# A change to a kernel

A Trainium2 kernel in Tile. Each change is traced through the code before it is run; then its result is given, and at the end why.

## The reference

~~~python
import numpy as np
import jax
import jax.numpy as jnp
def _softmax(x, axis=-1):
    return jax.nn.softmax(x, axis=axis)
def _gelu(x):
    return jax.nn.gelu(x, approximate=True)
def _silu(x):
    return jax.nn.silu(x)
def _sigmoid(x):
    return jax.nn.sigmoid(x)
def _layernorm(x, axis=-1, eps=1e-05):
    m = jnp.mean(x, axis=axis, keepdims=True)
    v = jnp.var(x, axis=axis, keepdims=True)
    return (x - m) / jnp.sqrt(v + eps)
def _scatter_add(tgt, idx, src, axis=0):
    return tgt.at[idx].add(src)
def _segment_sum(src, seg, n):
    return jax.ops.segment_sum(src, seg, n)
kernel_name = 'mk_adaln_d1_jaxref_r8_7e6d00'
def setup_inputs(seed: int=0):
    np.random.seed(seed)
    _w = jnp.asarray
    def _L0_attn_setup():
        import jax, jax.numpy as jnp
        import numpy as np
        B, S, D = (8, 256, 128)
        EPS = 1e-07
        def _loc_weights(steps):
            idx = jnp.arange(steps)
            location = jnp.abs(idx[None, :] - idx[:, None]).astype(jnp.float32)
            lw = 1.0 / (location + EPS) * (location != 0).astype(jnp.float32)
            return lw
        key = jax.random.key(seed)
        kx, kw = jax.random.split(key)
        x = jax.random.normal(kx, (B, S, D), dtype=jnp.float32)
        limit = float(np.sqrt(6.0 / (D + D)))
        W = jax.random.uniform(kw, (D, D), dtype=jnp.float32, minval=-limit, maxval=limit)
        b = jnp.zeros((D,), dtype=jnp.float32)
        return {'x': x, 'W': W, 'b': b}
    _L0_attn_in = _L0_attn_setup()
    def _L0_ffn_setup():
        import jax, jax.numpy as jnp
        import numpy as np
        D_MODEL, D_FF, N_EXPERTS, TOP_K = (128, 512, 8, 2)
        BATCH, SEQ = (2, 256)
        key = jax.random.key(seed)
        ks = jax.random.split(key, 10)
        s = 0.02
        return {'x': jax.random.normal(ks[0], (BATCH, SEQ, D_MODEL), jnp.float32), 'Wg': jax.random.normal(ks[1], (D_MODEL, N_EXPERTS), jnp.float32) * s, 'W1': jax.random.normal(ks[2], (N_EXPERTS, D_MODEL, D_FF), jnp.float32) * s, 'b1': jnp.zeros((N_EXPERTS, D_FF), jnp.float32), 'W2': jax.random.normal(ks[3], (N_EXPERTS, D_FF, D_MODEL), jnp.float32) * s, 'b2': jnp.zeros((N_EXPERTS, D_MODEL), jnp.float32), 'Ws1': jax.random.normal(ks[4], (D_MODEL, D_FF), jnp.float32) * s, 'bs1': jnp.zeros((D_FF,), jnp.float32), 'Ws2': jax.random.normal(ks[5], (D_FF, D_MODEL), jnp.float32) * s, 'bs2': jnp.zeros((D_MODEL,), jnp.float32)}
    _L0_ffn_in = _L0_ffn_setup()
    _L0_c = _w((lambda *s: np.random.randn(*s).astype(np.float32) * 0.05)(8, 128))
    _L0_wmod = _w((lambda *s: np.random.randn(*s).astype(np.float32) * 0.05)(128, 6 * 128) * 128 ** (-0.5))
    _d = {'L0_attn_x': _L0_attn_in['x'], 'L0_attn_W': _L0_attn_in['W'], 'L0_attn_b': _L0_attn_in['b'], 'L0_ffn_Wg': _L0_ffn_in['Wg'], 'L0_ffn_W1': _L0_ffn_in['W1'], 'L0_ffn_b1': _L0_ffn_in['b1'], 'L0_ffn_W2': _L0_ffn_in['W2'], 'L0_ffn_b2': _L0_ffn_in['b2'], 'L0_ffn_Ws1': _L0_ffn_in['Ws1'], 'L0_ffn_bs1': _L0_ffn_in['bs1'], 'L0_ffn_Ws2': _L0_ffn_in['Ws2'], 'L0_ffn_bs2': _L0_ffn_in['bs2'], 'L0_c': _L0_c, 'L0_wmod': _L0_wmod}
    _x0 = _d['L0_attn_x']
    _d['L0_attn_x'] = jax.random.normal(jax.random.fold_in(jax.random.key(seed), 1), (8, 1024, 128), dtype=_x0.dtype)
    del _x0
    return _d
def reference(L0_attn_x, L0_attn_W, L0_attn_b, L0_ffn_Wg, L0_ffn_W1, L0_ffn_b1, L0_ffn_W2, L0_ffn_b2, L0_ffn_Ws1, L0_ffn_bs1, L0_ffn_Ws2, L0_ffn_bs2, L0_c, L0_wmod):
    def _L0_attn_ref(x, W, b):
        import jax, jax.numpy as jnp
        import numpy as np
        B, S, D = (8, 256, 128)
        EPS = 1e-07
        def _loc_weights(steps):
            idx = jnp.arange(steps)
            location = jnp.abs(idx[None, :] - idx[:, None]).astype(jnp.float32)
            lw = 1.0 / (location + EPS) * (location != 0).astype(jnp.float32)
            return lw
        steps = x.shape[1]
        x_tran = jnp.matmul(x, W) + b
        weights = jnp.einsum('bsd,btd->bst', x_tran, x)
        lw = _loc_weights(steps)
        weights = jnp.exp(jnp.tanh(weights * lw))
        off_diag = 1.0 - jnp.eye(steps, dtype=weights.dtype)
        weights = weights * off_diag
        weights = weights / (jnp.sum(weights, axis=-1, keepdims=True) + EPS)
        return jnp.matmul(weights, x)
    def _L0_ffn_ref(x, Wg, W1, b1, W2, b2, Ws1, bs1, Ws2, bs2):
        import jax, jax.numpy as jnp
        import numpy as np
        D_MODEL, D_FF, N_EXPERTS, TOP_K = (128, 512, 8, 2)
        BATCH, SEQ = (2, 256)
        B, S, D = x.shape
        xf = x.reshape(B * S, D)
        T = B * S
        logits = xf @ Wg
        top_vals, top_idx = jax.lax.top_k(logits, TOP_K)
        top_w = jax.nn.softmax(top_vals, axis=-1)
        combine = jnp.zeros((T, N_EXPERTS), x.dtype).at[jnp.arange(T)[:, None], top_idx].add(top_w)
        h = jax.nn.relu(jnp.einsum('td,edf->tef', xf, W1) + b1)
        sparse = jnp.einsum('te,tef,efd->td', combine, h, W2)
        sparse = sparse + combine @ b2
        shared = jax.nn.relu(xf @ Ws1 + bs1) @ Ws2 + bs2
        out = sparse + shared
        return out.reshape(B, S, D)
    x = L0_attn_x
    mod = (_silu(L0_c) @ L0_wmod).reshape(L0_c.shape[0], 6, 1, -1)
    sa, ca, ga, sb, cb, gb = (mod[:, 0], mod[:, 1], mod[:, 2], mod[:, 3], mod[:, 4], mod[:, 5])
    ga = (2 * (ga >= 0) - 1) * jnp.maximum(jnp.abs(ga), 0.25)
    gb = (2 * (gb >= 0) - 1) * jnp.maximum(jnp.abs(gb), 0.25)
    h = _layernorm(x, axis=-1) * (1 + ca) + sa
    x = x + ga * _L0_attn_ref(h, L0_attn_W, L0_attn_b)
    h = _layernorm(x, axis=-1) * (1 + cb) + sb
    x = x + gb * _L0_ffn_ref(h, L0_ffn_Wg, L0_ffn_W1, L0_ffn_b1, L0_ffn_W2, L0_ffn_b2, L0_ffn_Ws1, L0_ffn_bs1, L0_ffn_Ws2, L0_ffn_bs2)
    return x
_drawn_inputs = setup_inputs
def setup_inputs(seed=0):
    import zlib
    import numpy as np
    out = dict(_drawn_inputs(seed))
    spreads = {'L0_attn_b': (0.0, 0.8),
     'L0_ffn_b1': (0.0, 0.8),
     'L0_ffn_b2': (0.0, 0.462),
     'L0_ffn_bs1': (0.0, 0.8),
     'L0_ffn_bs2': (0.0, 0.336)}
    factors = {'L0_attn_W': 8.0,
     'L0_ffn_Wg': 2.872,
     'L0_ffn_W1': 5.207,
     'L0_ffn_W2': 4.073,
     'L0_ffn_Ws1': 3.706,
     'L0_ffn_Ws2': 2.849}
    for name, (base, spread) in spreads.items():
        noise = np.random.default_rng([zlib.crc32(name.encode()), seed]).standard_normal(out[name].shape)
        drawn = base * np.exp(spread * noise) if base else spread * noise
        out[name] = jnp.asarray(drawn.astype(out[name].dtype))
    for name, factor in factors.items():
        out[name] = (out[name] * factor).astype(out[name].dtype)
    return out
~~~

## The kernel

This version passes the check below.

~~~python
from contextlib import ExitStack
import concourse.bass as bass
import concourse.tile as tile
from concourse import mybir
from concourse.masks import make_identity
from concourse._compat import with_exitstack
F32 = mybir.dt.float32
F32R = mybir.dt.float32r
BF16 = mybir.dt.bfloat16
I32 = mybir.dt.int32
AF = mybir.ActivationFunctionType
ALU = mybir.AluOpType
AX = mybir.AxisListType
PSUM = bass.MemoryType.PSUM
DRAM = bass.MemoryType.DRAM
LN_EPS = 1e-5
ATT_EPS = 1e-7
FLOOR = 0.25
LOWEST = -3.0e38
MAGIC = 0x5F3759DF
NOWHERE = 1 << 20
@with_exitstack
def kernel_body(
    ctx: ExitStack,
    tc: tile.TileContext,
    x: bass.AP,
    W: bass.AP,
    b_attn: bass.AP,
    Wg: bass.AP,
    W1: bass.AP,
    b1: bass.AP,
    W2: bass.AP,
    b2: bass.AP,
    Ws1: bass.AP,
    bs1: bass.AP,
    Ws2: bass.AP,
    bs2: bass.AP,
    c: bass.AP,
    wmod: bass.AP,
    out: bass.AP,
):
    nc = tc.nc
    B, S, D = x.shape
    E, _, DFF = W1.shape
    P = 128
    K = 2
    assert D == P
    NB = S // P
    H = 512
    NH = S // H
    HB = H // P
    FC = DFF // P
    G = 256
    GB = G // P
    NTOK = B * S
    CAP = NTOK + G
    NT = (NTOK * K + E * (G - 1)) // G
    R = D + 2
    NROW = E * CAP + G
    O_B1, O_W2 = 2 * DFF, 2 * DFF + FC
    O_B2 = O_W2 + FC * D
    WR = O_B2 + D
    PE, POOL = mybir.EngineType.PE, mybir.EngineType.Pool
    const = ctx.enter_context(tc.tile_pool(name="const", bufs=1))
    p1 = ctx.enter_context(tc.tile_pool(name="p1", bufs=1))
    p2 = ctx.enter_context(tc.tile_pool(name="p2", bufs=2))
    p3 = ctx.enter_context(tc.tile_pool(name="p3", bufs=3))
    p4 = ctx.enter_context(tc.tile_pool(name="p4", bufs=4))
    p8 = ctx.enter_context(tc.tile_pool(name="p8", bufs=8))
    small = ctx.enter_context(tc.tile_pool(name="small", bufs=2))
    dram = ctx.enter_context(tc.tile_pool(name="dram", bufs=1, space=DRAM))
    ps_mm = ctx.enter_context(tc.tile_pool(name="ps_mm", bufs=3, space=PSUM))
    ps_av = ctx.enter_context(tc.tile_pool(name="ps_av", bufs=3, space=PSUM))
    ps_tp = ctx.enter_context(tc.tile_pool(name="ps_tp", bufs=2, space=PSUM))
    def bank_mm(name: str):
        return ps_mm.tile([P, H], F32, tag="mm", name=name)
    def bank_av(name: str):
        return ps_av.tile([P, H], F32, tag="av", name=name)
    def bank_tp(name: str):
        return ps_tp.tile([P, H], F32, tag="tp", name=name)
    rows_d = dram.tile([NROW, R], F32, name="rows_d")
    res_d = dram.tile([NTOK * K, D], F32, name="res_d")
    wblk_d = dram.tile([E * P, WR], F32, name="wblk_d")
    mod_d = dram.tile([B, 6 * D], F32, name="mod_d")
    lw1_d = dram.tile([2 * S], F32, name="lw1_d")
    lwx_d = dram.tile([P * 2 * S], F32, name="lwx_d")
    wblk_v = wblk_d.rearrange("(e p) c -> e p c", p=P)
    NV = E * FC + FC + 1 + B
    R_BS1, R_BA, R_C = E * FC, E * FC + FC, E * FC + FC + 1
    vrows = const.tile([NV, P], F32, name="vrows")
    nc.scalar.dma_start(vrows[R_C:NV, :], c)
    nc.scalar.dma_start(vrows[0:R_BS1, :], b1.rearrange("e (f p) -> (e f) p", p=P))
    nc.scalar.dma_start(vrows[R_BS1:R_BA, :], bs1.rearrange("(f p) -> f p", p=P))
    nc.scalar.dma_start(vrows[R_BA:R_C, :], b_attn.rearrange("(o p) -> o p", o=1))
    x1s = [const.tile([P, NB, D], F32, name=f"x1_{b}") for b in range(B)]
    def load_x(b: int):
        nc.sync.dma_start(x1s[b], x[b].rearrange("(n p) d -> p n d", p=P))
    load_x(0)
    wmod_sb = p4.tile([P, 6 * D], F32, tag="wt", name="wmod_sb")
    nc.sync.dma_start(wmod_sb, wmod)
    W_sb = p4.tile([P, D], F32, tag="sh", name="W_sb")
    nc.scalar.dma_start(W_sb, W)
    ident = const.tile([P, P], F32, name="ident")
    make_identity(nc, ident)
    offdiag = const.tile([P, P], F32, name="offdiag")
    nc.gpsimd.memset(offdiag, 1.0)
    nc.gpsimd.affine_select(
        out=offdiag,
        in_=offdiag,
        compare_op=ALU.not_equal,
        fill=0.0,
        base=0,
        pattern=[[-1, P]],
        channel_multiplier=1,
    )
    LOFF = S - P
    LN = LOFF + S
    LW = 2 * S
    LC = LW // P
    off_i = p4.tile([P, LC], I32, tag="sh", name="off_i")
    nc.gpsimd.iota(off_i, pattern=[[1, LC]], base=-S, channel_multiplier=LC)
    off = p4.tile([P, LC], F32, tag="sh", name="off")
    lw1 = p4.tile([P, LC], F32, tag="sh", name="lw1")
    nc.vector.tensor_copy(off, off_i)
    nc.vector.scalar_tensor_tensor(off, off, -1.0, off, op0=ALU.mult, op1=ALU.max)
    nc.vector.tensor_scalar_add(lw1, off, ATT_EPS)
    nc.vector.reciprocal(lw1, lw1)
    nc.vector.scalar_tensor_tensor(lw1, off, 0.0, lw1, op0=ALU.not_equal, op1=ALU.mult)
    nc.scalar.dma_start(lw1_d.rearrange("(p c) -> p c", c=LC), lw1)
    nc.scalar.dma_start(
        lwx_d.rearrange("(p w) -> p w", w=LW), lw1_d.partition_broadcast(P)
    )
    lw = const.tile([P, LN], F32, name="lw")
    nc.scalar.dma_start(
        lw,
        lwx_d[P : P + P * (LW - 1)].rearrange("(p w) -> p w", w=LW - 1)[:, 0:LN],
    )
    pcol = bank_tp("pcol")
    nc.tensor.transpose(pcol[:, :NV], vrows, ident[:NV, :NV])
    cols = const.tile([P, NV], F32, name="cols")
    nc.vector.tensor_copy(cols, pcol[:, :NV])
    siluT = const.tile([P, B], F32, name="siluT")
    nc.scalar.activation(siluT, cols[:, R_C:NV], AF.Exp, scale=-1.0)
    nc.vector.tensor_scalar_add(siluT, siluT, 1.0)
    nc.vector.reciprocal(siluT, siluT)
    nc.vector.tensor_mul(siluT, siluT, cols[:, R_C:NV])
    def floored(g, sgn):
        nc.vector.tensor_scalar(sgn, g, 0.0, 2.0, op0=ALU.is_ge, op1=ALU.mult)
        nc.vector.tensor_scalar_add(sgn, sgn, -1.0)
        nc.vector.scalar_tensor_tensor(g, g, -1.0, g, op0=ALU.mult, op1=ALU.max)
        nc.vector.scalar_tensor_tensor(g, g, FLOOR, sgn, op0=ALU.max, op1=ALU.mult)
    sbc = p4.tile([P, P], F32, tag="sh", name="sbc")
    nc.vector.tensor_copy(sbc, siluT[:, 0:1].to_broadcast([P, P]))
    pm0 = bank_tp("pm0")[:, : 2 * D]
    nc.tensor.matmul(pm0, sbc, wmod_sb[:, 0 : 2 * D], start=True, stop=True)
    mod0 = p4.tile([P, 2, D], F32, tag="sh", name="mod0")
    nc.vector.tensor_copy(mod0[:, 0, :], pm0[:, 0:D])
    nc.vector.tensor_scalar_add(mod0[:, 1, :], pm0[:, D : 2 * D], 1.0)
    mrow = p3.tile([B, 6, D], F32, tag="hid", name="mrow")
    for j in range(2):
        pm = bank_tp(f"pm_{j}")
        nc.tensor.matmul(
            pm[:B, : 3 * D],
            siluT,
            wmod_sb[:, 3 * j * D : 3 * (j + 1) * D],
            start=True,
            stop=True,
        )
        nc.vector.tensor_copy(
            mrow[:, 3 * j : 3 * (j + 1), :].rearrange("b j d -> b (j d)"),
            pm[:B, : 3 * D],
        )
    msgn = p4.tile([B, D], F32, tag="sh", name="msgn")
    for j in (1, 4):
        nc.vector.tensor_scalar_add(mrow[:, j, :], mrow[:, j, :], 1.0)
    for j in (2, 5):
        floored(mrow[:, j, :], msgn)
    nc.sync.dma_start(mod_d, mrow.rearrange("b j d -> b (j d)"))
    mods = {}
    def load_mod(b: int):
        t = p2.tile([P, 5, D], F32, tag="mod", name=f"mod_{b}")
        nc.sync.dma_start(
            t.rearrange("p j d -> p (j d)"), mod_d[b, 0 : 5 * D].partition_broadcast(P)
        )
        mods[b] = t
    load_mod(0)
    gb = const.tile([P, B, D], F32, name="gb")
    nc.sync.dma_start(gb, mod_d[:, 5 * D : 6 * D].partition_broadcast(P))
    def split(hi, lo, src):
        nc.scalar.copy(hi, src)
        nc.vector.tensor_sub(lo, src, hi.bitcast(F32))
    W_hi = const.tile([P, D], F32R, name="W_hi")
    W_lo = const.tile([P, D], F32R, name="W_lo")
    split(W_hi, W_lo, W_sb)
    def normalize(dst, src, kind: str, name: str):
        st = small.tile([P, NB, nc.vector.BN_STATS_DIM], F32, tag=f"st{kind}", name=f"st_{name}")
        mv = small.tile([P, NB, nc.vector.BN_AGGR_DIM], F32, tag=f"mv{kind}", name=f"mv_{name}")
        for i in range(NB):
            nc.vector.bn_stats(st[:, i, :], src[:, i, :])
            nc.vector.bn_aggr(mv[:, i, :], st[:, i, :])
        v = small.tile([P, NB], F32, tag=f"v{kind}", name=f"v_{name}")
        nc.vector.tensor_scalar_add(v, mv[:, :, 1], LN_EPS)
        y = small.tile([P, NB], F32, tag=f"y{kind}", name=f"y_{name}")
        a = small.tile([P, NB], F32, tag=f"a{kind}", name=f"a_{name}")
        yi, vi = y.bitcast(I32), v.bitcast(I32)
        nc.vector.tensor_scalar(yi, vi, 1, None, op0=ALU.arith_shift_right)
        nc.vector.tensor_scalar(yi, yi, -1, MAGIC, op0=ALU.mult, op1=ALU.add)
        for _ in range(3):
            nc.vector.tensor_mul(a, y, y)
            nc.vector.scalar_tensor_tensor(a, a, -0.5, v, op0=ALU.mult, op1=ALU.mult)
            nc.vector.scalar_tensor_tensor(y, a, 1.5, y, op0=ALU.add, op1=ALU.mult)
        nc.vector.scalar_tensor_tensor(
            a, mv[:, :, 0], -1.0, y, op0=ALU.mult, op1=ALU.mult
        )
        for i in range(NB):
            nc.scalar.activation(
                dst[:, i, :],
                src[:, i, :],
                AF.Identity,
                bias=a[:, i : i + 1],
                scale=y[:, i : i + 1],
            )
    def transposed(hi, lo, src, name: str):
        n = hi.shape[-1] // P
        for g in range(0, n, HB):
            m = min(HB, n - g)
            pt = bank_tp(f"pt_{name}_{g}")
            for i in range(m):
                nc.tensor.transpose(pt[:, i * P : (i + 1) * P], src(g + i), ident)
            part = slice(g * P, (g + m) * P)
            split(hi[:, part], lo[:, part], pt[:, : m * P])
    def product3(acc, a_hi, a_lo, b_hi, b_lo):
        nc.tensor.matmul(acc, a_hi, b_hi, start=True, stop=False)
        nc.tensor.matmul(acc, a_hi, b_lo, start=False, stop=False)
        nc.tensor.matmul(acc, a_lo, b_hi, start=False, stop=True)
    hs, hTs, qTs, pavs, wts, openers = {}, {}, {}, {}, {}, {}
    QB = 3
    def norm1(b: int):
        mod = mods[b] if b else mod0
        eng = nc.gpsimd if b else nc.vector
        h = p2.tile([P, NB, D + 1], F32, tag="h", name=f"h_{b}")
        hd = h[:, :, 0:D]
        nc.gpsimd.memset(h[:, :, D : D + 1], 1.0)
        normalize(hd, x1s[b], "a", f"a{b}")
        eng.tensor_mul(hd, hd, mod[:, 1:2, :].to_broadcast([P, NB, D]))
        eng.tensor_add(hd, hd, mod[:, 0:1, :].to_broadcast([P, NB, D]))
        hs[b] = h
    def turn_h(b: int):
        h = hs[b]
        hT = p1.tile([P, 2, S], F32R, tag="hT", name=f"hT_{b}")
        transposed(hT[:, 0, :], hT[:, 1, :], lambda i: h[:, i, 0:D], f"h{b}")
        hTs[b] = hT
    def queries(b: int):
        hT = hTs[b]
        qT = p1.tile([P, 2, S], F32R, tag="qT", name=f"qT_{b}")
        for g in range(NH):
            q = slice(g * H, (g + 1) * H)
            pq = bank_mm(f"pq_{b}_{g}")
            product3(pq, W_hi, W_lo, hT[:, 0, q], hT[:, 1, q])
            ba = cols[:, R_BA : R_BA + 1]
            nc.scalar.activation(qT[:, 0, q], pq, AF.Identity, bias=ba)
            nc.vector.scalar_tensor_tensor(
                qT[:, 1, q],
                pq,
                ba,
                qT[:, 0, q].bitcast(F32),
                op0=ALU.add,
                op1=ALU.subtract,
            )
        qTs[b] = qT
    def scores(b: int, n: int):
        hT, qT = hTs[b], qTs[b]
        wt = p4.tile([P, S], F32, tag="wt", name=f"wt_{b}_{n}")
        keys = slice(n * P, (n + 1) * P)
        for g in range(NH):
            q = slice(g * H, (g + 1) * H)
            psc = bank_mm(f"psc_{b}_{n}_{g}")
            product3(psc, hT[:, 0, keys], hT[:, 1, keys], qT[:, 0, q], qT[:, 1, q])
            l0 = g * H - n * P + LOFF
            nc.vector.tensor_mul(wt[:, q], psc, lw[:, l0 : l0 + H])
        nc.scalar.activation(wt, wt, AF.Tanh)
        nc.scalar.activation(wt, wt, AF.Exp)
        nc.vector.tensor_mul(wt[:, keys], wt[:, keys], offdiag)
        wts[b, n] = wt
    def attend(b: int, n: int):
        h, wt = hs[b], wts.pop((b, n))
        if n == 0:
            pavs[b] = [bank_av(f"pav_{b}_{i}") for i in range(0, NB, QB)]
        for i in range(NB):
            o = (i % QB) * (D + 1)
            opens = n == 0 and i % QB == 0
            with ExitStack() as after:
                if n == 0 and not opens:
                    after.enter_context(tc.issue_after(openers[b, i // QB]))
                mm = nc.tensor.matmul(
                    pavs[b][i // QB][:, o : o + D + 1],
                    wt[:, i * P : (i + 1) * P],
                    h[:, n, :],
                    start=opens,
                    stop=(n == NB - 1 and i in (QB - 1, 2 * QB - 1, NB - 1)),
                )
            if opens:
                openers[b, i // QB] = mm.ins
    def attended(b: int):
        mod, x1 = mods[b], x1s[b]
        for j, pa in enumerate(pavs.pop(b)):
            m = min(QB, NB - j * QB)
            pv = pa[:, : m * (D + 1)].rearrange("p (i d) -> p i d", d=D + 1)
            den = small.tile([P, QB], F32, tag="den", name=f"den_{b}_{j}")
            nc.vector.tensor_scalar_add(den[:, :m], pv[:, :, D], ATT_EPS)
            nc.vector.reciprocal(den[:, :m], den[:, :m])
            av = p4.tile([P, QB, D], F32, tag="sh", name=f"av_{b}_{j}")
            for i in range(m):
                nc.vector.scalar_tensor_tensor(
                    av[:, i, :],
                    pv[:, i, 0:D],
                    den[:, i : i + 1],
                    mod[:, 2, :],
                    op0=ALU.mult,
                    op1=ALU.mult,
                )
            xp = x1[:, j * QB : j * QB + m, :]
            nc.vector.tensor_add(xp, xp, av[:, :m, :])
    Wgx = const.tile([P, 2, E], F32R, name="Wgx")
    ws1 = const.tile([P, 2, DFF], F32R, name="ws1")
    ws2 = const.tile([P, FC, D], F32, name="ws2")
    rank = const.tile([P, NB, E], F32, name="rank")
    ecap = const.tile([P, NB, E], F32, name="ecap")
    before = const.tile([P, P], BF16, name="before")
    ones = const.tile([P, P], BF16, name="ones")
    cum = const.tile([P, 2, NB + 1, E], BF16, name="cum")
    bs2x = const.tile([2, G], F32R, name="bs2x")
    ones2 = const.tile([2, P], F32R, name="ones2")
    pad = const.tile([P, GB, R], F32, name="pad")
    first = const.tile([P, E], F32, name="first")
    wrow = const.tile([P, E], F32, name="wrow")
    upto = const.tile([P, E, E], F32, name="upto")
    t_f = const.tile([P, 1], F32, name="t_f")
    def row_group(ins):
        tc.add_to_no_dep_group("rows", ins)
    def row_writer(ins):
        tc.declare_no_dep(ins, group="rows", reason="each writes rows of its own")
        row_group(ins)
    def iota_f32(dst, pattern, base, mult, name: str):
        t = p4.tile(list(dst.shape), I32, tag="sh", name=name)
        nc.gpsimd.iota(t, pattern=pattern, base=base, channel_multiplier=mult)
        nc.vector.tensor_copy(dst, t)
    def routing_constants():
        Wg_sb = p4.tile([P, E], F32, tag="sh", name="Wg_sb")
        nc.sync.dma_start(Wg_sb, Wg)
        split(Wgx[:, 0, :], Wgx[:, 1, :], Wg_sb)
        iota_f32(rank, [[0, NB], [-1, E]], E, 0, "rank_i")
        iota_f32(ecap, [[0, NB], [CAP, E]], 0, 0, "ecap_i")
        iota_f32(first, [[CAP, E]], -E * CAP, G, "first_i")
        iota_f32(wrow, [[P, E]], 0, 0, "wrow_i")
        iota_f32(t_f, [[0, 1]], 0, 1, "t_i")
        nc.gpsimd.memset(upto, 1.0)
        nc.gpsimd.affine_select(
            out=upto,
            in_=upto,
            compare_op=ALU.is_ge,
            fill=0.0,
            base=0,
            pattern=[[1, E], [-1, E]],
            channel_multiplier=0,
        )
        nc.gpsimd.memset(ones, 1.0)
        nc.gpsimd.affine_select(
            out=before,
            in_=ones,
            compare_op=ALU.is_gt,
            fill=0.0,
            base=0,
            pattern=[[1, P]],
            channel_multiplier=-1,
        )
        nc.gpsimd.memset(cum, 0.0)
        nc.gpsimd.memset(pad, 0.0)
        nc.gpsimd.memset(pad.bitcast(I32)[:, :, D : D + 1], NOWHERE)
        w = nc.sync.dma_start(
            rows_d[E * CAP : NROW, :].rearrange("(p n) d -> p n d", n=GB), pad
        )
        row_writer(w.ins)
    def mixture_constants():
        w1f = p4.tile([P, DFF], F32, tag="sh", name="ws1_f")
        nc.sync.dma_start(w1f, Ws1)
        split(ws1[:, 0, :], ws1[:, 1, :], w1f)
        nc.sync.dma_start(ws2, Ws2.rearrange("(f p) d -> p f d", p=P))
        nc.gpsimd.memset(ones2.bitcast(F32), 1.0)
        bf = p4.tile([1, G], F32, tag="sh", name="bs2_f")
        for i in range(GB):
            nc.sync.dma_start(
                bf[:, i * D : (i + 1) * D], bs2.rearrange("(o d) -> o d", o=1)
            )
        blo = p4.tile([1, G], F32R, tag="sh", name="bs2_lo")
        split(bs2x[0:1, :], blo, bf)
        nc.sync.dma_start(bs2x[1:2, :].bitcast(F32), blo.bitcast(F32))
        nc.sync.dma_start(
            wblk_v[:, :, O_B1:O_W2].rearrange("e p f -> p e f"),
            cols[:, 0:R_BS1].rearrange("p (e f) -> p e f", f=FC),
        )
        for e in range(E):
            nc.sync.dma_start(
                wblk_v[e, :, O_W2:O_B2].rearrange("p (f d) -> p f d", d=D),
                W2[e].rearrange("(f p) d -> p f d", p=P),
            )
            nc.sync.dma_start(wblk_v[e, :, O_B2:WR], b2[e].partition_broadcast(P))
            f = p4.tile([P, DFF], F32, tag="sh", name=f"w1f_{e}")
            nc.sync.dma_start(f, W1[e])
            s = p3.tile([P, 2, DFF], F32R, tag="hid", name=f"w1s_{e}")
            split(s[:, 0, :], s[:, 1, :], f)
            nc.sync.dma_start(
                wblk_v[e, :, 0:O_B1], s.rearrange("p j f -> p (j f)").bitcast(F32)
            )
    def first_of_largest(v, name: str):
        m = small.tile([P, NB], F32, tag=f"m{name[0]}", name=f"m_{name}")
        nc.vector.tensor_reduce(m, v, AX.X, ALU.max)
        oh = small.tile([P, NB, E], F32, tag=f"oh{name[0]}", name=f"oh_{name}")
        nc.vector.tensor_tensor(
            oh, v, m.unsqueeze(2).to_broadcast([P, NB, E]), ALU.is_equal
        )
        nc.vector.tensor_mul(oh, oh, rank)
        r = small.tile([P, NB], F32, tag="r", name=f"r_{name}")
        nc.vector.tensor_reduce(r, oh, AX.X, ALU.max)
        nc.vector.tensor_tensor(
            oh, oh, r.unsqueeze(2).to_broadcast([P, NB, E]), ALU.is_equal
        )
        return m, oh
    h2Ts, sts, lgTs, picks, plis = {}, {}, {}, {}, {}
    def norm2(b: int):
        mod = mods[b]
        st = p2.tile([P, NB, K, R], F32, tag="stage", name=f"stage_{b}")
        hd = st[:, :, 0, 0:D]
        normalize(hd, x1s[b], "f", f"f{b}")
        nc.vector.tensor_mul(hd, hd, mod[:, 4:5, :].to_broadcast([P, NB, D]))
        nc.vector.tensor_add(hd, hd, mod[:, 3:4, :].to_broadcast([P, NB, D]))
        nc.scalar.copy(st[:, :, 1, 0:D], hd)
        nc.gpsimd.iota(
            st.bitcast(I32)[:, :, :, D],
            pattern=[[K * P, NB], [1, K]],
            base=b * S * K,
            channel_multiplier=K,
        )
        sts[b] = st
    def turn_m(b: int):
        st = sts[b]
        h2T = p3.tile([P, 2, S], F32R, tag="big", name=f"h2T_{b}")
        transposed(h2T[:, 0, :], h2T[:, 1, :], lambda i: st[:, i, 0, 0:D], f"m{b}")
        h2Ts[b] = h2T
    def logits(b: int):
        h2T = h2Ts[b]
        lgTs[b] = []
        for g in range(NH):
            q = slice(g * H, (g + 1) * H)
            pgT = bank_tp(f"pgT_{b}_{g}")[: 2 * E, :]
            for j in range(2):
                nc.tensor.matmul(
                    pgT,
                    Wgx.rearrange("p j e -> p (j e)"),
                    h2T[:, j, q],
                    start=(j == 0),
                    stop=(j == 1),
                )
            lg = p4.tile([2 * E, H], F32, tag="sh", name=f"lgT_{b}_{g}")
            nc.scalar.copy(lg, pgT)
            lgTs[b].append(lg)
    def pick(b: int):
        lgT = lgTs.pop(b)
        plg = bank_tp(f"plg_{b}")[:, : NB * 2 * E].rearrange("p (n e) -> p n e", e=2 * E)
        for i in range(NB):
            nc.tensor.transpose(
                plg[:, i, :],
                lgT[i // HB][:, (i % HB) * P : (i % HB + 1) * P],
                ident[: 2 * E, : 2 * E],
            )
        lg = small.tile([P, NB, E], F32, tag="lg", name=f"lg_{b}")
        nc.scalar.copy(lg, plg[:, :, E : 2 * E])
        nc.vector.tensor_add(lg, plg[:, :, 0:E], lg)
        m1, oh1 = first_of_largest(lg, f"1_{b}")
        nc.vector.scalar_tensor_tensor(lg, oh1, LOWEST, lg, op0=ALU.mult, op1=ALU.add)
        m2, oh2 = first_of_largest(lg, f"2_{b}")
        ohs = small.tile([P, NB, E], BF16, tag="ohs", name=f"ohs_{b}")
        nc.vector.tensor_add(ohs, oh1, oh2)
        cm, nx = cum[:, b % 2], cum[:, (b + 1) % 2]
        for i in range(NB):
            nc.vector.tensor_add(cm[:, i + 1, :], cm[:, i, :], ohs[:, i, :])
        nc.vector.tensor_copy(nx[:, 0, :], cm[:, NB, :])
        st = sts[b]
        w1, w2 = st[:, :, 0, D + 1], st[:, :, 1, D + 1]
        nc.vector.tensor_sub(m2, m2, m1)
        nc.scalar.activation(m2, m2, AF.Exp)
        nc.vector.tensor_scalar_add(m1, m2, 1.0)
        nc.vector.reciprocal(w1, m1)
        nc.vector.tensor_mul(w2, m2, w1)
        picks[b] = oh1, oh2, ohs
    def place(b: int):
        oh1, oh2, ohs = picks.pop(b)
        cm = cum[:, b % 2]
        ppl = bank_tp(f"ppl_{b}")[:, : NB * E]
        nc.tensor.matmul(
            ppl, before, ohs.rearrange("p n e -> p (n e)"), start=True, stop=False
        )
        nc.tensor.matmul(
            ppl, ones, cm[:, 0:NB, :].rearrange("p n e -> p (n e)"), start=False, stop=True
        )
        pl = small.tile([P, NB, E], F32, tag="pl", name=f"pl_{b}")
        nc.vector.tensor_add(pl, ppl.rearrange("p (n e) -> p n e", e=E), ecap)
        plf = small.tile([P, NB, K], F32, tag="plf", name=f"plf_{b}")
        pk = small.tile([P, NB, E], F32, tag="pk", name=f"pk_{b}")
        for k, oh in enumerate((oh1, oh2)):
            nc.vector.tensor_mul(pk, pl, oh)
            nc.vector.tensor_reduce(plf[:, :, k], pk, AX.X, ALU.add)
        pli = small.tile([P, NB, K], I32, tag="pli", name=f"pli_{b}")
        nc.vector.tensor_copy(pli, plf)
        plis[b] = pli
    def scatter(b: int, blocks):
        st, pli = sts[b], plis[b]
        for i in blocks:
            for k in range(K):
                s = nc.gpsimd.indirect_dma_start(
                    out=rows_d,
                    out_offset=bass.IndirectOffsetOnAxis(ap=pli[:, i, k : k + 1], axis=0),
                    in_=st[:, i, k, :],
                    in_offset=None,
                    bounds_check=NROW - 1,
                    oob_is_err=False,
                )
                row_writer(s.ins)
    def full_tiles(b: int):
        return max(0, -((E * (G - 1) - K * S * (b + 1)) // G))
    tabs, started = {}, {}
    tile_stage = []
    def table(b: int, n: int):
        last = b == B - 1
        assert n <= P
        pn = bank_tp(f"pn_{b}")[:, :E]
        nc.tensor.matmul(pn, ones, cum[:, (b + 1) % 2, 0, :], start=True, stop=True)
        def vec(tag: str, dt=F32, w: int = E):
            return small.tile([P, w], dt, tag=f"t_{tag}", name=f"t_{tag}_{b}")
        cnt = vec("cnt")
        nc.vector.tensor_copy(cnt, pn)
        if last:
            ends = vec("ends", I32)
            nc.vector.tensor_add(ends, cnt, ecap[:, 0, :])
            for e in range(E):
                r = nc.sync.value_load(
                    ends[0:1, e : e + 1], min_val=e * CAP, max_val=e * CAP + NTOK
                )
                w = nc.sync.dma_start(
                    rows_d[bass.ds(r, G), :].rearrange("(p n) d -> p n d", n=GB), pad
                )
                row_writer(w.ins)
        ni = vec("ni", I32)
        nc.vector.tensor_scalar_add(ni, cnt, float(G - 1 if last else 0))
        nc.vector.tensor_scalar(
            ni, ni, G.bit_length() - 1, None, op0=ALU.arith_shift_right
        )
        left = vec("left")
        nc.vector.tensor_copy(left, ni)
        done = started.get("done")
        if done is not None:
            nc.vector.tensor_sub(left, left, done)
        ee = small.tile([P, E, E], F32, tag="t_ee", name=f"t_ee_{b}")
        nc.vector.tensor_mul(ee, upto, left.unsqueeze(1).to_broadcast([P, E, E]))
        end = vec("end")
        nc.vector.tensor_reduce(end, ee, AX.X, ALU.add)
        beg = vec("beg")
        nc.vector.tensor_sub(beg, end, left)
        here, past = vec("here"), vec("past")
        nc.vector.tensor_scalar(here, beg, t_f, None, op0=ALU.is_le)
        nc.vector.tensor_scalar(past, end, t_f, None, op0=ALU.is_le)
        nc.vector.tensor_sub(here, here, past)
        row = vec("row")
        if done is None:
            nc.vector.tensor_scalar_mul(row, beg, -1.0)
        else:
            nc.vector.tensor_sub(row, done, beg)
        nc.vector.scalar_tensor_tensor(
            row, row, float(G), first, op0=ALU.mult, op1=ALU.add
        )
        nc.vector.tensor_mul(row, row, here)
        sel = vec("sel", F32, 2)
        nc.vector.tensor_reduce(sel[:, 0:1], row, AX.X, ALU.add)
        nc.vector.tensor_scalar_add(sel[:, 0:1], sel[:, 0:1], float(E * CAP))
        nc.vector.tensor_mul(here, here, wrow)
        nc.vector.tensor_reduce(sel[:, 1:2], here, AX.X, ALU.add)
        tt = vec("tt", I32, 2)
        nc.vector.tensor_copy(tt, sel)
        if not last:
            new = vec("new")
            nc.vector.tensor_scalar(new, beg, -1.0, float(n), op0=ALU.mult, op1=ALU.add)
            nc.vector.scalar_tensor_tensor(
                new, new, 0.0, left, op0=ALU.max, op1=ALU.min
            )
            if done is not None:
                nc.vector.tensor_add(new, new, done)
            started["done"] = new
        for i in range(n):
            tabs[len(tile_stage)] = tt, i
            tile_stage.append(b)
    xrs, wbs, rhTs, hids = {}, {}, {}, {}
    XR = [(p8, "xr")] * 8
    WB = [(p3, "wb")] * 3
    XR_END = XR + [(p2, "h")] * 2
    WB_END = WB + [(p1, "hT"), (p1, "qT"), (p2, "stage"), (p2, "stage")]
    def fetch_rows(t: int):
        tt, i = tabs[t]
        r = nc.sync.value_load(tt[i : i + 1, 0:1], min_val=0, max_val=E * CAP)
        bufs = XR_END if tile_stage[t] == B - 1 else XR
        pool, tag = bufs[t % len(bufs)]
        xr = pool.tile([P, GB, R], F32, tag=tag, name=f"xr_{t}")
        w = nc.sync.dma_start(
            xr, rows_d[bass.ds(r, G), :].rearrange("(p n) d -> p n d", n=GB)
        )
        row_group(w.ins)
        xrs[t] = xr
    def fetch_weights(t: int):
        tt, i = tabs[t]
        r = nc.sync.value_load(tt[i : i + 1, 1:2], min_val=0, max_val=(E - 1) * P)
        bufs = WB_END if tile_stage[t] == B - 1 else WB
        pool, tag = bufs[t % len(bufs)]
        wb = pool.tile([P, WR], F32R, tag=tag, name=f"wb_{t}")
        nc.sync.dma_start(wb.bitcast(F32), wblk_d[bass.ds(r, P), :])
        wbs[t] = wb
    def turn(t: int):
        hT = p4.tile([P, 2, G], F32R, tag="rhT", name=f"rhT_{t}")
        xr = xrs[t]
        transposed(hT[:, 0, :], hT[:, 1, :], lambda i: xr[:, i, 0:D], f"r{t}")
        rhTs[t] = hT
    def up(name: str, w, hT_hi, hT_lo, bias):
        hid = p3.tile([P, FC, G], F32, tag="hid", name=f"hid_{name}")
        for f in range(0, FC, 2):
            pu = bank_mm(f"pu_{name}_{f}").rearrange("p (k g) -> p k g", k=2)
            for k in range(2):
                fs = slice((f + k) * P, (f + k + 1) * P)
                product3(pu[:, k, :], w[:, 0, fs], w[:, 1, fs], hT_hi, hT_lo)
            for k in range(2):
                nc.scalar.activation(
                    hid[:, f + k, :], pu[:, k, :], AF.Relu, bias=bias(f + k)
                )
        return hid
    def down(acc, hid, w, opened: bool):
        for i in range(GB):
            o = slice(i * P, (i + 1) * P)
            for f in range(FC):
                nc.tensor.matmul(
                    acc[:, o],
                    hid[:, f, o],
                    w[:, f, :],
                    start=(f == 0 and not opened),
                    stop=(f == FC - 1 and (i == GB - 1 or not opened)),
                )
    def up_routed(t: int):
        hT, wb = rhTs.pop(t), wbs[t]
        hids[t] = up(
            f"r{t}",
            wb[:, 0:O_B1].rearrange("p (j f) -> p j f", j=2),
            hT[:, 0, :],
            hT[:, 1, :],
            lambda f: wb.bitcast(F32)[:, O_B1 + f : O_B1 + f + 1],
        )
    def down_routed(t: int):
        xr, hid, wf = xrs.pop(t), hids.pop(t), wbs.pop(t).bitcast(F32)
        pd = bank_tp(f"pd_r{t}")[:, :G]
        down(pd, hid, wf[:, O_W2:O_B2].rearrange("p (f d) -> p f d", d=D), False)
        y = p3.tile([P, GB, D], F32, tag="ry", name=f"ry_{t}")
        nc.vector.tensor_add(
            y,
            pd.rearrange("p (i d) -> p i d", d=D),
            wf[:, O_B2:WR].unsqueeze(1).to_broadcast([P, GB, D]),
        )
        nc.vector.tensor_mul(
            y, y, xr[:, :, D + 1 : D + 2].to_broadcast([P, GB, D])
        )
        for i in range(GB):
            s = nc.gpsimd.indirect_dma_start(
                out=res_d,
                out_offset=bass.IndirectOffsetOnAxis(
                    ap=xr.bitcast(I32)[:, i, D : D + 1], axis=0
                ),
                in_=y[:, i, :],
                in_offset=None,
                bounds_check=NTOK * K - 1,
                oob_is_err=False,
            )
            tc.declare_no_dep(s.ins, group="res", reason="each writes rows of its own")
            tc.add_to_no_dep_group("res", s.ins)
    def up_shared(b: int, r: int):
        h2T = h2Ts[b]
        q = slice(r * G, (r + 1) * G)
        hids[b, r] = up(
            f"s{b}_{r}",
            ws1,
            h2T[:, 0, q],
            h2T[:, 1, q],
            lambda f: cols[:, R_BS1 + f : R_BS1 + f + 1],
        )
    def down_shared(b: int, r: int):
        pd = bank_tp(f"pd_s{b}_{r}")[:, :G]
        nc.tensor.matmul(pd, ones2, bs2x, start=True, stop=False)
        down(pd, hids.pop((b, r)), ws2, True)
        t = p3.tile([P, GB, D], F32, tag="ry", name=f"sh_{b}_{r}")
        nc.vector.tensor_mul(
            t,
            pd.rearrange("p (i d) -> p i d", d=D),
            gb[:, b : b + 1, :].to_broadcast([P, GB, D]),
        )
        xp = x1s[b][:, r * GB : (r + 1) * GB, :]
        nc.gpsimd.tensor_add(xp, xp, t)
    units = []
    at = {"unit": 0, "rows": 0, "weights": 0, "turn": 0, "down": 0}
    def share(b: int):
        units.extend((b, r) for r in range(S // G))
    def tiles(n: int):
        k = sum(1 for u in units if isinstance(u, int))
        units.extend(range(k, k + n))
    def ahead(what: str, upto: int, do, ready):
        while at[what] < min(upto, len(units)):
            u = units[at[what]]
            if isinstance(u, int):
                if not ready(u):
                    break
                do(u)
            at[what] += 1
    def fetch():
        i = at["unit"]
        ahead("rows", i + 5, fetch_rows, lambda t: t in tabs)
        ahead("weights", i + 4, fetch_weights, lambda t: t in tabs)
    def fill(n: int):
        for _ in range(n):
            i = at["unit"]
            fetch()
            ahead("turn", i + 3, turn, lambda t: t in xrs)
            if i < len(units):
                u = units[i]
                up_routed(u) if isinstance(u, int) else up_shared(*u)
                at["unit"] += 1
            if at["down"] < i:
                u = units[at["down"]]
                down_routed(u) if isinstance(u, int) else down_shared(*u)
                at["down"] += 1
    def combine(b: int):
        x1 = x1s[b]
        y = p3.tile([P, NB, K, D], F32, tag="big", name=f"res_{b}")
        src = res_d[b * S * K : (b + 1) * S * K, :]
        nc.sync.dma_start(
            y.rearrange("p n k d -> p n (k d)"),
            src.rearrange("(n p k) d -> p n (k d)", p=P, k=K),
        )
        u = y[:, :, 0, :]
        nc.gpsimd.tensor_add(u, u, y[:, :, 1, :])
        nc.vector.tensor_mul(u, u, gb[:, b : b + 1, :].to_broadcast([P, NB, D]))
        nc.vector.tensor_add(u, u, x1)
        nc.sync.dma_start(out[b].rearrange("(n p) d -> p n d", p=P), u)
    quota = {1: 2, 2: 4, 3: 8, 4: 10, 5: 10, 6: 10, 7: 8}
    held = {3: 6, 4: 6, 5: 6, 6: 7, 7: 7}
    with tc.manual_schedule(engines={PE, POOL}):
        norm1(0)
        turn_h(0)
        queries(0)
        routing_constants()
        mixture_constants()
        sent = 0
        for b in range(B):
            if b + 1 < B:
                load_x(b + 1)
                load_mod(b + 1)
            steps = {4: turn_m, 5: logits, 6: pick, 7: place} if b else {}
            if b == 1:
                share(0)
                share(1)
            elif 3 <= b < B - 2:
                tiles(held[b])
                share(b - 1)
            elif b >= B - 2:
                tiles(held[b])
            lo = 8 if b == 1 else 0
            for n in range(NB + 2):
                if n < NB:
                    scores(b, n)
                if n == NB and b + 1 < B:
                    turn_h(b + 1)
                if n == NB + 1 and b + 1 < B:
                    queries(b + 1)
                if n >= 2:
                    attend(b, n - 2)
                if n == 0 and b:
                    norm2(b - 1)
                if n == 1 and b >= 3:
                    k = full_tiles(b - 2) - sent
                    table(b - 2, k)
                    sent += k
                if n in steps:
                    steps[n](b - 1)
                if n == 3 and b + 1 < B:
                    norm1(b + 1)
                if b and n >= 8:
                    scatter(b - 1, range((n - 8) * 3, (n - 7) * 3))
                if b > 1 and n == 0:
                    scatter(b - 2, range(6, NB))
                if b and n >= lo:
                    m = NB + 2 - lo
                    k = quota[b] * (n - lo + 1) // m - quota[b] * (n - lo) // m
                    fill(k)
            attended(b)
        b = B - 1
        norm2(b)
        scatter(b - 1, range(6, NB))
        k = full_tiles(b - 1) - sent
        table(b - 1, k)
        sent += k
        tiles(sent - sum(1 for u in units if isinstance(u, int)))
        fill(5)
        turn_m(b)
        fill(1)
        logits(b)
        fill(1)
        pick(b)
        fill(2)
        place(b)
        scatter(b, range(NB))
        fill(len(units) - at["unit"])
        table(b, NT - sent)
        tiles(NT - sent)
        for b in range(B - 3, B):
            share(b)
        fill(len(units) + 1 - at["unit"])
        for b in range(B):
            combine(b)
_INS = [
    "L0_attn_x",
    "L0_attn_W",
    "L0_attn_b",
    "L0_ffn_Wg",
    "L0_ffn_W1",
    "L0_ffn_b1",
    "L0_ffn_W2",
    "L0_ffn_b2",
    "L0_ffn_Ws1",
    "L0_ffn_bs1",
    "L0_ffn_Ws2",
    "L0_ffn_bs2",
    "L0_c",
    "L0_wmod",
]
_OUTS = [((8, 1024, 128), "float32")]
def kernel(**inputs):
    import numpy as _np
    import concourse.bacc as _bacc
    import concourse.tile as _tile
    from concourse import mybir as _mybir
    from concourse.bass_utils import run_bass_kernel_spmd as _run
    nc = _bacc.Bacc("TRN2", target_bir_lowering=False, num_devices=1)
    arrays, args = {}, []
    for name in _INS:
        a = _np.ascontiguousarray(inputs[name])
        arrays[f"in_{name}_dram"] = a
        args.append(nc.dram_tensor(f"in_{name}_dram", a.shape, _mybir.dt.from_np(a.dtype), kind="ExternalInput").ap())
    for i, (shape, dtype) in enumerate(_OUTS):
        dt = _mybir.dt.from_np(_np.dtype(dtype))
        args.append(nc.dram_tensor(f"out_{i}_dram", shape, dt, kind="ExternalOutput").ap())
    with _tile.TileContext(nc) as tc:
        kernel_body(tc, *args)
    r = _run(nc, [arrays], core_ids=[0])
    got = tuple(r.results[0][f"out_{i}_dram"] for i in range(len(_OUTS)))
    return got[0]
~~~

## The check

Each version is built for the chip and then run in the instruction-level simulator with its race detector on. The run must end, and the outputs must be finite and agree with the reference within bounds. A version can fail by a data race, a semaphore race, a deadlock, NaN or inf, wrong values, a read of memory that it has not written, or a refusal by the build. The simulator fills memory that was never written with NaN and refuses most reads of bytes that still belong to an earlier tile. Tile gives a tile its slot at its first write; tiles of one tag take their slots in the order in which the code first writes them, while other ready work may be reordered; a deadlock over slots is found when the kernel is built.

## Change 1, to the kernel above

~~~diff
--- before.py
+++ after.py
@@ -708,12 +708,14 @@
         xp = x1s[b][:, r * GB : (r + 1) * GB, :]
         nc.gpsimd.tensor_add(xp, xp, t)
     units = []
-    at = {"unit": 0, "rows": 0, "weights": 0, "turn": 0, "down": 0}
-    def share(b: int):
-        units.extend((b, r) for r in range(S // G))
-    def tiles(n: int):
-        k = sum(1 for u in units if isinstance(u, int))
-        units.extend(range(k, k + n))
+    tiles = iter(range(NT))
+    QS = S // G
+    for b, n in enumerate((0, 6, 6, 6, 19 + 12)):
+        units += [(b, r) for r in range(QS)] + [t for t, _ in zip(tiles, range(n))]
+    last_full = len(units)
+    units += list(tiles) + [(b, r) for b in range(5, B) for r in range(QS)]
+    at = {"rows": 0, "weights": 0, "turn": 0, "up": 0, "down": 0, "call": 0}
+    called = {}
     def ahead(what: str, upto: int, do, ready):
         while at[what] < min(upto, len(units)):
             u = units[at[what]]
@@ -723,18 +725,24 @@
                 do(u)
             at[what] += 1
     def fetch():
-        i = at["unit"]
-        ahead("rows", i + 5, fetch_rows, lambda t: t in tabs)
+        i = at["up"]
+        at["call"] += 1
+        ahead("rows", i + 6, fetch_rows, lambda t: t in tabs)
         ahead("weights", i + 4, fetch_weights, lambda t: t in tabs)
+        for t in xrs:
+            called.setdefault(t, at["call"])
     def fill(n: int):
         for _ in range(n):
-            i = at["unit"]
+            i = at["up"]
             fetch()
-            ahead("turn", i + 3, turn, lambda t: t in xrs)
+            ahead(
+                "turn", i + 3, turn, lambda t: t in xrs and called[t] + 2 <= at["call"]
+            )
+            ahead("turn", i + 1, turn, lambda t: True)
             if i < len(units):
                 u = units[i]
                 up_routed(u) if isinstance(u, int) else up_shared(*u)
-                at["unit"] += 1
+                at["up"] += 1
             if at["down"] < i:
                 u = units[at["down"]]
                 down_routed(u) if isinstance(u, int) else down_shared(*u)
@@ -752,8 +760,13 @@
         nc.vector.tensor_mul(u, u, gb[:, b : b + 1, :].to_broadcast([P, NB, D]))
         nc.vector.tensor_add(u, u, x1)
         nc.sync.dma_start(out[b].rearrange("(n p) d -> p n d", p=P), u)
-    quota = {1: 2, 2: 4, 3: 8, 4: 10, 5: 10, 6: 10, 7: 8}
-    held = {3: 6, 4: 6, 5: 6, 6: 7, 7: 7}
+    plan = {
+        0: (0,) * 10,
+        1: (0, 0, 0, 0, 0, 0, 0, 0, 1, 1),
+        2: (0, 1, 0, 1, 0, 0, 1, 0, 1, 0),
+        3: (1, 0, 1, 0, 0, 1, 1, 1, 1, 1),
+        7: (1, 1, 1, 1, 1, 1, 1, 1, 1, 1),
+    }
     with tc.manual_schedule(engines={PE, POOL}):
         norm1(0)
         turn_h(0)
@@ -765,16 +778,7 @@
             if b + 1 < B:
                 load_x(b + 1)
                 load_mod(b + 1)
-            steps = {4: turn_m, 5: logits, 6: pick, 7: place} if b else {}
-            if b == 1:
-                share(0)
-                share(1)
-            elif 3 <= b < B - 2:
-                tiles(held[b])
-                share(b - 1)
-            elif b >= B - 2:
-                tiles(held[b])
-            lo = 8 if b == 1 else 0
+            steps = {4: turn_m, 5: logits, 6: pick, 8: place} if b else {}
             for n in range(NB + 2):
                 if n < NB:
                     scores(b, n)
@@ -784,9 +788,11 @@
                     queries(b + 1)
                 if n >= 2:
                     attend(b, n - 2)
+                if b > 1 and n == 0:
+                    scatter(b - 2, range(6, NB))
                 if n == 0 and b:
                     norm2(b - 1)
-                if n == 1 and b >= 3:
+                if n == 0 and b >= 3:
                     k = full_tiles(b - 2) - sent
                     table(b - 2, k)
                     sent += k
@@ -796,20 +802,15 @@
                     norm1(b + 1)
                 if b and n >= 8:
                     scatter(b - 1, range((n - 8) * 3, (n - 7) * 3))
-                if b > 1 and n == 0:
-                    scatter(b - 2, range(6, NB))
-                if b and n >= lo:
-                    m = NB + 2 - lo
-                    k = quota[b] * (n - lo + 1) // m - quota[b] * (n - lo) // m
-                    fill(k)
+                fetch()
+                fill(plan.get(b, (1,) * 10)[n])
             attended(b)
         b = B - 1
+        scatter(b - 1, range(6, NB))
         norm2(b)
-        scatter(b - 1, range(6, NB))
         k = full_tiles(b - 1) - sent
         table(b - 1, k)
         sent += k
-        tiles(sent - sum(1 for u in units if isinstance(u, int)))
         fill(5)
         turn_m(b)
         fill(1)
@@ -819,12 +820,8 @@
         fill(2)
         place(b)
         scatter(b, range(NB))
-        fill(len(units) - at["unit"])
         table(b, NT - sent)
-        tiles(NT - sent)
-        for b in range(B - 3, B):
-            share(b)
-        fill(len(units) + 1 - at["unit"])
+        fill(len(units) + 1 - at["up"])
         for b in range(B):
             combine(b)
 _INS = [
~~~

### Trace

1. Hunks in order.
 - Hunk 1: `share` and `tiles(n)` become a static `units` list, built from `tiles = iter(range(NT))` and `zip`; `at` gains `up` and `call`.
 - Hunk 2: row prefetch goes from i+5 to i+6 (tag `xr`, 8 slots); `called` delays `turn`, with a fallback at i+1 (tag `rhT`, 4 slots).
 - Hunk 3: `plan` replaces `quota` and `held`.
 - Hunk 4: unit pushes are removed; `place` moves from n=7 to n=8 (PSUM tag `tp`).
 - Hunk 5: the late scatter moves ahead of `norm2`; `table` moves from n=1 to n=0.
 - Hunk 6: `fetch()` runs every n, `fill` follows `plan`.
 - Hunks 7 and 8: the tail is reordered and the late pushes are dropped.

2. Sizes. NTOK = 8192, K = 2, E = 8, G = 256. NT = (16384 + 8·255)//256 = 18424//256 = 71. QS = 1024/256 = 4. `full_tiles(b)` = -((2040 - 2048(b+1))//256), which gives 1, 9, 17, 25, 33, 41, 49 for b = 0..6. The literal `19 + 12` with three sixes sums to 49, which equals `full_tiles(6)`, so the intended split is 49 full tiles and 22 late ones.

3. Does the list hold every tile? The line is `[t for t, _ in zip(tiles, range(n))]`. `zip` advances its first argument before its second. At b=0, n=0, it takes 0 from `tiles`, then finds `range(0)` exhausted and stops. The value 0 has left the shared iterator and is in no unit.
 - b=1, n=6: pairs take 1..6; the seventh attempt takes 7, then `range(6)` ends. 7 is lost.
 - b=2: 8..13 kept, 14 lost.
 - b=3: 15..20 kept, 21 lost.
 - b=4, n=31: 22..52 kept, 53 lost.
 - `list(tiles)` then gives 54..70, 17 tiles.
 Kept: 49 + 17 = 66 of 71. Tiles 0, 7, 14, 21 and 53 are in no unit.

4. Does a lost tile get processed another way? `ahead`, `fill` and both stages of `down` take their tile number only from `units[...]`. `table` records `tabs[len(tile_stage)] = tt, i` for all 71, but recording moves no data. `down_routed(t)` is the sole writer of `res_d`, through `indirect_dma_start(out=res_d, ...)`. No memset of `res_d` is printed. So five tiles never write their results.

5. Do those tiles hold real tokens? Tiles 0, 7, 14 and 21 have indices below 49, so each is a full group of 256 real rows: `table` for non-last stages counts only `cnt >> 8` whole groups. That is at least 1024 rows of `res_d`, from 16384, left without a writer. Tile 53 is of the last stage and may have some rows of `pad`; it adds nothing needed here.

6. Does the build stop before the simulator meets this? The fallback `ahead("turn", i + 1, turn, lambda t: True)` would raise a KeyError at `xrs[t]` if a unit came up before its table. Positions: share 0 at 0..3, share 1 at 4..7, tiles 1..6 at 8..13, share 2 at 14..17, tiles 8..13 at 18..23, share 3 at 24..27, tiles 15..20 at 28..33, share 4 at 34..37, tiles 22..52 at 38..68.
 - b=1 plan sum 2, b=2 sum 4, so `up` is 6 entering b=3.
 - b=3 sum 7: units 6..12, tiles up to 5; table(1) supplied 0..8 at n=0.
 - b=4: units 13..22, tiles up to 12, below 17.
 - b=5: units 23..32, tiles up to 19, below 25.
 - b=6: units 33..42, up to tile 26, below 33.
 - b=7: units 43..52, up to tile 36, below 41.
 - Tail 5+1+1+2 = 9: units 53..61, tiles up to 45, below 49.
 The rest run after `table(b, NT - sent)`, with n = 22 ≤ P. No KeyError.

7. Slots. Rows reach unit i+5 while unit i-1 is still awaiting `down`: seven live at most, against 8 of tag `xr`. `turn` reaches i+2, at most three live `rhT` against 4. The `big` tag has 3: h2T_3 (b=4, n=4) replaces h2T_0, whose units 0..3 end in b=2; h2T_4 replaces h2T_1, units ended in b=3; h2T_5 replaces h2T_2, ended in b=4; h2T_6 and h2T_7 replace h2T_3 and h2T_4, ended in b=5 and b=6. Shares 5..7 sit at the list's end and use the three live ones. No cycle over slots shows here. `wb` has three slots with prefetch to i+3, the unchanged reach; the waiting load needs only earlier `down` work.

8. Moved order. `place` at n=8 runs through `steps[n](b - 1)` above `scatter(b - 1, ...)` in the same trip, so `plis` exists. `table(b-2)` at n=0 follows `scatter(b - 2, range(6, NB))` in the same trip, so the rows of that stage have all been issued before `fetch_rows`, which joins group `rows` without `declare_no_dep` and so keeps its dependence on the writers. `cum[:, (b-1)%2, 0]` was written by `pick(b-2)` one block earlier. These places close.

9. What meets the gap? `combine(b)` loads `res_d[b * S * K : (b + 1) * S * K, :]` whole into `y`, so it reads the at least 1024 unwritten rows. They hold NaN by the simulator's fill. `res_d` has no earlier tile, so the refusal of stale bytes is not the likely message; the fill is.

10. Weighing. The loss in step 3 is certain on every schedule and depends on plain Python. Nothing before `combine` was found to fail. The cause is memory that nobody wrote, but the forecast is that it shows as NaN in the combine stage; a direct report of an unwritten read is the second possibility.

Verdict before the run: it produces NaN or inf (chance of passing: 2 in 100).

### Result

The version produced NaN or inf.

~~~text
NonfiniteError: res_d_88 has 65536 nan elements, 25%
~~~

## Trying a fix

Step 3 found it: `zip(tiles, range(n))` discards tiles 0, 7, 14, 21 and 53. The message's 65536 elements are 512 rows of 128, 25% of the 2048 rows that one `combine` loads from `res_d`; likely they are tiles 0 and 7.

~~~diff
--- before.py
+++ after.py
@@ -712,5 +712,5 @@
     QS = S // G
     for b, n in enumerate((0, 6, 6, 6, 19 + 12)):
-        units += [(b, r) for r in range(QS)] + [t for t, _ in zip(tiles, range(n))]
+        units += [(b, r) for r in range(QS)] + [t for _, t in zip(range(n), tiles)]
     last_full = len(units)
     units += list(tiles) + [(b, r) for b in range(5, B) for r in range(QS)]
~~~

With `range(n)` first, an exhausted quota takes nothing from `tiles`: 49 full tiles, then 22, make all 71. The tail now starts at unit 53, tile 33, and ends at tile 41, still below 49. Rows keep seven live tiles against 8 `xr` slots. Every `tt` has its weight loads issued before the table two stages later. The main risk is a hidden slot or ordering fault of the longer prefetch; none was found, so a pass is expected. Chance of passing: 90 in 100.

The patched version passed the check.

The run confirms that with `zip(range(n), tiles)` the kernel passes (not run on a chip). One reordered call cures the fault: all 71 tiles are dealt, and no order is added and no overlap or part of the change given up. The longer row prefetch, the delayed `turn` and the moved `table` and `place` passed together with it; no run tested them alone. The code shows no other `zip` to mend.

## Why change 1 failed

The deciding rule is Python's own: `zip` advances its arguments from left to right and stops at the first exhausted one, so whatever a shared iterator on the left has just yielded is gone. Before the change `units.extend(range(k, k + n))` took consecutive numbers from no shared iterator, counting `k` from the units already listed.

A chip would be harmed too: by the code, the rows of four full tiles, 0, 7, 14 and 21, would enter `out` without their expert results (not run).

The trace in hindsight. Steps 3, 4 and 5 decided it and hold. One false count stands in step 1: "Hunks 7 and 8" names an eighth hunk, while the diff has seven: the tail's reordering, `scatter(b - 1, range(6, NB))` ahead of `norm2(b)`, is in the sixth, and the late pushes are dropped in the sixth and the seventh. The result settles step 9's doubt between fill and refusal: NaN is reported in `res_d` itself. It also settles that the build was not stopped first, as step 6 argued. Step 7 left the `XR_END` and `WB_END` tags unexamined, so its slot conclusion was partial; a slot deadlock is found when the kernel is built, so the NaN result by itself shows that this version had none.

To carry over. When a change deals numbered work out of a shared iterator with `zip`, check which argument is advanced first, then count the items dealt against the total that must be written before a full-range read.
